# A change to a kernel

A Trainium2 kernel in raw Bass. Each change is traced through the code before it is run; then its result is given, and at the end why.

## The inputs

From the reference program:

~~~python
kernel_name = 'mk_adaln_d1_jaxref_r2_8eb56f'
_drawn_inputs = setup_inputs
def setup_inputs(seed: int=0):
    np.random.seed(seed)
    _w = jnp.asarray
    def _L0_attn_setup():
        import jax, jax.numpy as jnp
        import numpy as np
        DIM = 512
        EPS = 1e-12
        def _rmsnorm(x, gamma):
            norm = jnp.sqrt(jnp.sum(x * x, axis=-1, keepdims=True))
            scale = jnp.asarray(np.sqrt(x.shape[-1]), x.dtype)
            return x / jnp.maximum(norm, EPS) * scale * gamma
        key = jax.random.key(seed)
        k1, k2, k3 = jax.random.split(key, 3)
        b, n, d = (2, 2048, DIM)
        x = jax.random.normal(k1, (b, n, d), dtype=jnp.float32)
        w_qkva = jax.random.normal(k2, (3 * d, d), dtype=jnp.float32) * (1.0 / np.sqrt(d))
        gamma = jnp.ones((d,), dtype=jnp.float32)
        return {'x': x, 'gamma': gamma, 'w_qkva': w_qkva}
    _L0_attn_in = _L0_attn_setup()
    def _L0_ffn_setup():
        import jax, jax.numpy as jnp
        import numpy as np
        K = 2
        CAP_FACTOR = 1.25
        key = jax.random.key(seed)
        ks = jax.random.split(key, 6)
        B, T, C, H, E = (8, 1024, 512, 2048, 8)
        return {'x': jax.random.normal(ks[0], (B, T, C), dtype=jnp.float32), 'Wr': jax.random.normal(ks[1], (C, E), dtype=jnp.float32) * 0.02, 'W1': jax.random.normal(ks[2], (E, C, H), dtype=jnp.float32) * 0.02, 'b1': jax.random.normal(ks[3], (E, H), dtype=jnp.float32) * 0.02, 'W2': jax.random.normal(ks[4], (E, H, C), dtype=jnp.float32) * 0.02, 'b2': jax.random.normal(ks[5], (E, C), dtype=jnp.float32) * 0.02}
    _L0_ffn_in = _L0_ffn_setup()
    _L0_c = _w((lambda *s: np.random.randn(*s).astype(np.float32) * 0.05)(4, 512))
    _L0_wmod = _w((lambda *s: np.random.randn(*s).astype(np.float32) * 0.05)(512, 6 * 512) * 512 ** (-0.5))
    _d = {'L0_attn_x': _L0_attn_in['x'], 'L0_attn_gamma': _L0_attn_in['gamma'], 'L0_attn_w_qkva': _L0_attn_in['w_qkva'], 'L0_ffn_Wr': _L0_ffn_in['Wr'], 'L0_ffn_W1': _L0_ffn_in['W1'], 'L0_ffn_b1': _L0_ffn_in['b1'], 'L0_ffn_W2': _L0_ffn_in['W2'], 'L0_ffn_b2': _L0_ffn_in['b2'], 'L0_c': _L0_c, 'L0_wmod': _L0_wmod}
    _x0 = _d['L0_attn_x']
    _d['L0_attn_x'] = jax.random.normal(jax.random.fold_in(jax.random.key(seed), 1), (4, 2048, 512), dtype=_x0.dtype)
    del _x0
    return _d
def setup_inputs(seed=0):
    import zlib
    import numpy as np
    out = dict(_drawn_inputs(seed))
    spreads = {'L0_attn_gamma': (1.0, 0.2)}
    factors = {'L0_ffn_Wr': 4.154,
     'L0_ffn_W1': 4.39,
     'L0_ffn_b1': 8.0,
     'L0_ffn_W2': 3.63,
     'L0_ffn_b2': 26.619}
    for name, (base, spread) in spreads.items():
        noise = np.random.default_rng([zlib.crc32(name.encode()), seed]).standard_normal(out[name].shape)
        drawn = base * np.exp(spread * noise) if base else spread * noise
        out[name] = jnp.asarray(drawn.astype(out[name].dtype))
    for name, factor in factors.items():
        out[name] = (out[name] * factor).astype(out[name].dtype)
    return out
~~~

## The kernel

This version passes the check below. Parts that the changes do not touch are left out, as marked.

~~~python
from contextlib import ExitStack
import concourse.bass as bass
from concourse import mybir
ALU = mybir.AluOpType
ACT = mybir.ActivationFunctionType
AX = mybir.AxisListType.X
F32 = mybir.dt.float32
F16 = mybir.dt.float16
I32 = mybir.dt.int32
ABSMAX = bass.bass_isa.ReduceOp.absmax
P = 128
B, T, D = 4, 2048, 512
# ... lines 13 to 17 left out
CAP = int(T / E * 1.25)
# ... lines 19 to 24 left out
UNIT = 2 * CAP
UT = UNIT // P
# ... lines 27 to 54 left out
HALF = D // 2
# ... lines 56 to 66 left out
def build_program(nc, x, gamma, wq, wr, w1, b1, w2, b2, ct, wmod, out):
    xf = x.rearrange("b t d -> (b t) d")
    rows = nc.dram_tensor("slot_rows", [NSLOTS, ROW // 2], I32, kind="Internal").ap()
    mod_rows = nc.dram_tensor("mod_rows", [B, MODW], F32, kind="Internal").ap()
    with ExitStack() as ctx:
        def sb(name, shape, dt):
            return ctx.enter_context(nc.sbuf_tensor(name, shape, dt))
        def sem(name):
            return ctx.enter_context(nc.semaphore(name))
# ... lines 76 to 81 left out
        reg_e = sb("reg_e", [P, 15392], F32)
# ... lines 83 to 86 left out
        xbuf = reg_b[:, :].bitcast(F32).rearrange("p (s t d) -> p s t d", s=4, t=TB)
        wqs = reg_c[:, 0:8 * 3 * D].rearrange("p (s c e) -> p s c e", s=2, c=KC)
        xns = reg_c[:, 8 * 3 * D:8 * 3 * D + 16 * BLK].rearrange("p (u s c n) -> p u s c n", u=2, s=2, c=KC)
        wmod_hi = reg_b[:, :].bitcast(F32)[:, 2 * 2048:].rearrange("p (q n) -> p q n", q=2)
        areg = reg_a[:, :].bitcast(F32)
        h1 = areg[:, 0:TB * D].rearrange("p (t d) -> p t d", t=TB)
        xrow = areg[:, TB * D:2 * TB * D].bitcast(F16).rearrange("p (t n) -> p t n", t=TB)
        modr = areg[:, 2 * TB * D:2 * TB * D + MODW]
        junka = areg[:, 8192 - 3 * BLK // 2:8192].bitcast(mybir.dt.bfloat16).rearrange("p (u n) -> p u n", u=3)
        assert 2 * TB * D + MODW <= 8192 - 3 * BLK // 2
        at = [0]
        def part(words):
            at[0] += words
            return reg_e[:, at[0] - words:at[0]]
        h2 = part(TB * D).rearrange("p (t d) -> p t d", t=TB)
        row = part(2 * TB * ROW // 2).bitcast(F16).rearrange("p (u t n) -> p u t n", u=2, t=TB)
        sig = part(2 * BLK).rearrange("p (u n) -> p u n", u=2)
        scn = part(KC * BLK).rearrange("p (c n) -> p c n", c=KC)
        yT = part(KC * BLK).rearrange("p (c n) -> p c n", c=KC)
        mods = part(4 * D).rearrange("p (m d) -> p m d", m=4)
        h2T = part(8 * BLK // 2).bitcast(F16).rearrange("p (c n) -> p c n", c=8)
        rowf = row.rearrange("p u t n -> p (u t n)").bitcast(F32).rearrange("p (u t n) -> p u t n", u=2, t=TB)
        assert at[0] == 15392
        wq_raw = reg_e[:, 2 * TB * D:2 * TB * D + KC * 3 * D].rearrange("p (c e) -> p c e", c=KC)
        modt = reg_e[:, TB * D:TB * D + 2 * D]
        at[0] = 0
        xT = part(8 * UNIT).bitcast(F16).rearrange("p (u c n) -> p u c n", u=2, c=8)
        x_raw, x_mix = xT[:, 0, :, :], xT[:, 1, :, :]
        x32 = reg_e[:, 8736:8736 + 4 * UNIT].rearrange("p (c n) -> p c n", c=KC)
        part_of = reg_e[:, 8736:8736 + 8 * CAP].rearrange("p (u n) -> p u n", u=8)
        half_h = H // 2
        wide = half_h // 2
        stage_q = reg_d[:, 0:4 * half_h].rearrange("p (q c h) -> p q c h", q=4, c=2)
        w_11 = [w1s[s][:, 0:2, 0:half_h] for s in range(2)]
        w_12 = [w1s[s][:, 2:4, 0:half_h] for s in range(2)]
        w_22 = [w1s[s][:, 2:4, half_h:H] for s in range(2)]
        w_s3 = [w1s[s][:, 0:2, half_h:H] for s in range(2)]
        d16 = reg_d[:, 4 * half_h:].bitcast(F16).rearrange("p (w s c h) -> p w s c h", w=2, s=2, c=2)
        w_s1 = [d16[:, 0, s, :, :] for s in range(2)]
        w_s2 = [d16[:, 1, s, :, :] for s in range(2)]
# ... lines 127 to 134 stand in the diff
        s_sum = reg_d[:, 2048:4096].bitcast(F16).rearrange("p (g s c n) -> p g s c n", g=2, s=2, c=NP)
        t_sum3 = part16[:, 0:2048].bitcast(F16).rearrange("p (s c d) -> p s c d", s=2, c=NP)
        s_sum3 = mix32[:, 0:2048].bitcast(F16).rearrange("p (g s c n) -> p g s c n", g=2, s=2, c=NP)
        copy_1 = part16[:, 2048:2048 + 2 * HALF].rearrange("p (g d) -> p g d", g=2)
        copy_2 = mix32[:, 2048:2048 + 2 * HALF].rearrange("p (g d) -> p g d", g=2)
        rt = reg_e[:, 9248:9248 + 4 * CAP].rearrange("p (u n) -> p u n", u=4)
        b2t = reg_e[:, 11296:11296 + D]
        gbt = reg_e[:, 12320:12320 + 6 * D].rearrange("p (v k d) -> p v k d", v=2, k=3)
        late = reg_b[:, :].bitcast(F32)
        scn_late = late[:, 0:KC * BLK].rearrange("p (c n) -> p c n", c=KC)
        sig_late = late[:, KC * BLK:KC * BLK + 2 * BLK].rearrange("p (u n) -> p u n", u=2)
        def scn_of(n):
            return scn_late if n >= NB - 2 else scn
        def sig_of(n):
            return sig_late if n == NB - 1 else sig
        def xT_of(v):
            return xT0 if v == 0 else x_raw
        rowi = rowf.rearrange("p u t n -> p (u t n)").bitcast(I32).rearrange("p (u t n) -> p u t n", u=2, t=TB)
        gm = sb("gm", [P, 2, UT, 4], F32)
        gmi = gm[:, :, :, :].rearrange("p u t n -> p (u t n)").bitcast(I32).rearrange("p (u t n) -> p u t n", u=2, t=UT)
        zrow = sb("zrow", [P, ROW // 2], I32)
        zid = sb("zid", [P, 1], I32)
        ident32 = sb("ident32", [P, P], F32)
        upper = sb("upper", [P, P], F16)
        ones = sb("ones", [P, P], F16)
        junk = sb("junk", [P, 3, BLK], mybir.dt.bfloat16)
        cts = sb("cts", [P, KC, B], F32)
        csig = sb("csig", [P, KC, B], F32)
        silc = sb("silc", [P, KC, B], F32)
        gam = sb("gam", [P, KC], F32)
        gams = sb("gams", [P, KC], F32)
        gsc = sb("gsc", [P, KC], F32)
        wrr = sb("wrr", [P, KC, E], F32)
        wrs = sb("wrs", [P, 2, KC, E], F16)
        gaS = sb("gaS", [P, KC, B], F32)
        cga = sb("cga", [P, KC], F32)
        irT = sb("irT", [P, B], F32)
        ir = sb("ir", [P, 1], F32)
        shb = sb("shb", [P, B, 2], F32)
# ... lines 174 to 176 left out
        inv2 = sb("inv2", [P, 2, 3], F32)
# ... lines 178 to 224 left out
        meta = sb("meta", [P, 2, UT, 3], F32)
        midx = sb("midx", [P, 2, UT], I32)
        gt = sb("gt", [P, 3, UT], F32)
# ... lines 228 to 237 left out
        bank = [ctx.enter_context(nc.psum_tensor(f"bank{i}", [P, 512], F32)) for i in range(8)]
# ... lines 239 to 241 left out
        bank_h, bank_y = bank[0:4], [bank[4], bank[7]]
# ... lines 243 to 246 left out
        def tiles(v):
            return SHARED_TILES if shared(v) else tuple(range(UT))
        def out_bank(e, u, i):
            if shared(2 * e + u):
                return (bank_u[pairs_to(2 * e + 1) % 3], top[0], low[0], top[1], low[1])[i]
            return bank_y[i % 2]
# ... lines 253 to 255 left out
        def w2_part(r, c):
            return w2s[:, :, r * NP:(r + 1) * NP, c * HALF:(c + 1) * HALF]
# ... lines 258 to 348 left out
        s_gate = sem("s_gate")
        s_mm1 = sem("s_mm1")
        s_r = sem("s_r")
        s_hhi = sem("s_hhi")
        s_hlo = sem("s_hlo")
        s_fill = sems("s_fill", 4)
        s_rel = sems("s_rel", 4)
        s_nch = sem("s_nch")
        s_ahi = sem("s_ahi")
        s_alo = sem("s_alo")
        s_ssum = sem("s_ssum")
        s_shi = sem("s_shi")
        s_chi = sem("s_chi")
        s_x32 = sem("s_x32")
        s_thi = sem("s_thi")
        s_tlo = sem("s_tlo")
        s_p1 = sem("s_p1")
        s_p2 = sem("s_p2")
        s_p3 = sem("s_p3")
        s_p4 = sem("s_p4")
        s_p5 = sem("s_p5")
        s_p6 = sem("s_p6")
        s_p7 = sem("s_p7")
        s_r0 = sem("s_r0")
        s_r1c = sem("s_r1c")
        s_r2c = sem("s_r2c")
        s_q21 = sem("s_q21")
        s_c11 = sem("s_c11")
        s_c12 = sem("s_c12")
        s_c22 = sem("s_c22")
        s_h11 = sem("s_h11")
        s_h12 = sem("s_h12")
        s_h21 = sem("s_h21")
        s_h22 = sem("s_h22")
        s_l11 = sem("s_l11")
        s_l12 = sem("s_l12")
        s_l21 = sem("s_l21")
        s_l22 = sem("s_l22")
        s_mm2 = sem("s_mm2")
        s_yd = sem("s_yd")
        s_yo = sem("s_yo")
        s_add = sems("s_add", 2)
        s_ssum2 = sem("s_ssum2")
        s_tsum = sem("s_tsum")
        s_prod = sem("s_prod")
        s_copy = sem("s_copy")
        s_padd = sem("s_padd")
        s_passed = sem("s_passed")
        block = ctx.enter_context(nc.Block())
        def wait(eng, s, value):
            if isinstance(value, int) and value <= 0:
                return
            eng.wait_ge(s, value)
        def wait_alone(eng, s, value):
            wait(eng, s, value)
            eng.sem_inc(s_passed, 1)
        def attn_steps(step):
            for i in range(NB):
                step(i // 4, i % 4, i)
        def has(i, off):
            return 0 <= i + off < NB
        def rel(q, j, off):
            return q + (j + off) // 4, (j + off) % 4
        def rt_at(q, j):
            return (BPB * NRT + 1) * q + NRT * j + NRT + 1
        def tok(ap, n):
            return ap[bass.ds(n * BLK, BLK), :].rearrange("(t p) d -> p t d", p=P)
        def fill_max(e, which):
            return 8 * e - 6 + 2 * which
        def fill_w1(e):
            return 8 * e - 2 if e else 0
        def fill_w2(e):
            return 8 * e
        def pairs_to(v):
            return NP * (v - PLAIN)
        rows16 = rows.bitcast(F16)
        def slot_cols(v):
            return rows16[bass.ds(v * UNIT, UNIT), 0:2 * D]
        def slot_meta(v):
            return rows[bass.ds(v * UNIT, UNIT), META:META + 4].rearrange("(t p) n -> p t n", p=P)
        @block.sync
        def _(sp):
            def load_x(q, j):
                sp.dma_start(xbuf[:, j, :, :], tok(xf, 4 * q + j)).then_inc(s_x[j], 16)
# ... lines 433 to 534 left out
            def load_b(e):
# ... lines 536 to 538 left out
                wait(sp, s_yd, 2 * UT * e + 2)
                sp.dma_start(b2t, b2[e:e + 1, :].to_broadcast([P, D])).then_inc(s_b2, 16)
# ... lines 541 to 560 left out
            def load_gb():
                sp.wait_ge(s_lg, TB * NB)
                sp.wait_ge(s_h2, TB * NB)
                for v in range(2):
                    for k, (p0, p1, b) in ((0, (0, P, 0)), (1, (0, P // 2, 0)), (1, (P // 2, P, 1)), (2, (0, P, 1))):
                        sp.dma_start(gbt[p0:p1, v, k, :], mod_rows[2 * v + b:2 * v + b + 1, 5 * D:6 * D]
# ... lines 567 to 575 left out
                for k in range(2):
                    sp.wait_ge(s_send[k], 16 * 2 * TB * NB // 2)
                sp.wait_ge(s_xt, 16)
                load_unit(1, 1)
                bring_w1(0, fill_w1(0), 1)
                bring_w1(1, fill_max(1, 0), 0)
                for e in range(E):
                    if e > 0:
                        bring_w2(e, fill_w2(e), 1)
                        load_b(e)
                        next_unit(2 * e + 1)
                    if e + 1 < E:
                        if e > 0:
                            sp.wait_ge(s_prod, prod(e, 4, 1))
                            bring_w1(e + 1, fill_max(e + 1, 0), 0)
                        bring_w1(e + 1, fill_max(e + 1, 0), 1)
                        bring_w2(e + 1, fill_max(e + 1, 1), 0)
                        bring_w2(e + 1, fill_max(e + 1, 1), 1)
                        bring_w1(e + 1, fill_w1(e + 1), 0)
                        next_unit(2 * e + 2)
                        bring_w1(e + 1, fill_w1(e + 1), 1)
                        bring_w2(e + 1, fill_w2(e + 1), 0)
            turn_x(0, 0)
            load_x(0, 1)
            sp.wait_ge(s_zrow, 1)
            sp.dma_start(out[TOKENS:TOKENS + P, :], zrow[:, :].bitcast(F32)[:, 0:D]).then_inc(s_init, 16)
            sp.wait_ge(s_modmm, ROW_DONE[5])
            load_x(0, 2)
            load_x(0, 3)
            sp.wait_ge(s_dch, 10)
            sp.dma_start(mod_rows[:, 2 * D:5 * D], modr[0:B, 2 * D:5 * D]).then_inc(s_modw, 16)
            sp.dma_start(mod_rows[:, 6 * D:], modr[0:B, 6 * D:]).then_inc(s_modw, 16)
            sp.wait_ge(s_modw, 32)
            load_mod(0, 3, s_mb)
            sp.dma_start(shb[:, :, :], mod_rows[:, 6 * D:6 * D + 2].unsqueeze(0).to_broadcast([P, B, 2])).then_inc(s_shb, 16)
            attn_steps(step)
            experts()
            for h in range(2):
                i = 2 * UT - 1 + h
                sp.wait_ge(s_add[i % 2], 16 * (UT * (E - 1) + i // 2 + 1))
        @block.gpsimd
        def _(pool):
            g = nc.gpsimd
            g.memset(ident32[:, :], 0.0).then_inc(s_const, 1)
            g.memset(upper[:, :], 1.0).then_inc(s_const, 1)
            g.iota(idi[:, :], [[P, TB]], base=0, channel_multiplier=1).then_inc(s_const, 1)
            g.memset(zrow[:, :], 0).then_inc(s_const, 1)
            pool.wait_ge(s_const, 4)
            g.iota(zid[:, :], [[1, 1]], base=TOKENS, channel_multiplier=1).then_inc(s_const, 1)
            g.affine_select(out=ident32[:, :], in_=ident32[:, :], compare_op=ALU.not_equal, fill=1.0, base=0,
                            pattern=[[-1, P]], channel_multiplier=1).then_inc(s_const, 1)
            g.affine_select(out=upper[:, :], in_=upper[:, :], compare_op=ALU.is_ge, fill=0.0, base=-1,
                            pattern=[[1, P]], channel_multiplier=-1).then_inc(s_const, 1)
            g.memset(half[:, :], -0.5).then_inc(s_const, 1)
            g.memset(eps[:, :], 1e-5).then_inc(s_const, 1)
            g.memset(pmy[:, :], 0.0).then_inc(s_const, 1)
            pool.wait_ge(s_const, 10)
            def rstd1(n):
                wait(pool, s_var1, TB * n + TB)
                wait(pool, s_h1, TB * n)
                g.tensor_tensor(rs1[:, :], vs1[:, :], eps[:, :], ALU.add).then_inc(s_r1a, 1)
                wait(pool, s_r1a, n + 1)
                g.tensor_tensor(rs1[:, :], rs1[:, :], half[:, :], ALU.pow).then_inc(s_r1, 1)
            def rnorm1(n):
                wait_alone(pool, s_sq, TB * n + TB)
                wait_alone(pool, s_xlo, TB * n)
                g.tensor_scalar(rn1[:, :], ss1[:, :], 1e-24 / D / XSCALE ** 2, None, ALU.max).then_inc(s_rna, 1)
                wait(pool, s_rna, n + 1)
                g.tensor_tensor(rn1[:, :], rn1[:, :], half[:, :], ALU.pow).then_inc(s_rn, 1)
            def rstd2(n):
                wait(pool, s_var2, TB * n + TB)
                wait(pool, s_h2, TB * n)
                g.tensor_tensor(rs2[:, :], vs2[:, :], eps[:, :], ALU.add).then_inc(s_r2a, 1)
                wait(pool, s_r2a, n + 1)
                g.tensor_tensor(rs2[:, :], rs2[:, :], half[:, :], ALU.pow).then_inc(s_r2, 1)
            def step(q, j, i):
                n = 4 * q + j
                if has(i, 1):
                    rnorm1(n + 1)
                if has(i, -1):
                    rstd2(n - 1)
                if has(i, -2):
                    pq, pj = rel(q, j, -2)
                    wait_alone(pool, s_rt, rt_at(pq, pj) + NRT + (pj == BPB - 1))
                    wait_alone(pool, s_init, 16 * (2 * E * (pq + 1) + 1))
                    for k in range(2):
                        for t in range(TB):
                            g.indirect_dma_start(
                                out=rows, out_offset=bass.IndirectOffsetOnAxis(ap=sli[:, pj % 2, k, t:t + 1], axis=0),
                                in_=rowi[:, pj % 2, t, :], in_offset=None, bounds_check=NSLOTS - 1,
                                oob_is_err=False).then_inc(s_send[pj % 2], 16)
                if has(i, 2):
                    rstd1(n + 2)
            def all_max(e, which):
                if e == 0:
                    wait_alone(pool, s_wch, 16)
                    src = wmx[:, 5:6]
                else:
                    wait_alone(pool, s_nch, NLINK * (e - 1) + (8 if which else 3))
                    src = wm[:, which, 9:10]
                g.partition_all_reduce(wmg[:, which:which + 1], src, P, ABSMAX).then_inc(s_wall, 1)
            rstd1(0)
            rnorm1(0)
            rstd1(1)
            attn_steps(step)
            def scatter(n):
                q, j = n // 4, n % 4
                wait_alone(pool, s_rt, rt_at(q, j) + NRT + (j == BPB - 1))
                for k in range(2):
                    for t in range(TB):
                        g.indirect_dma_start(
                            out=rows, out_offset=bass.IndirectOffsetOnAxis(ap=sli[:, j % 2, k, t:t + 1], axis=0),
                            in_=rowi[:, j % 2, t, :], in_offset=None, bounds_check=NSLOTS - 1,
                            oob_is_err=False).then_inc(s_send[j % 2], 16)
            rstd2(NB - 1)
            g.partition_all_reduce(pmy[:, 1:2], pmy[:, 0:1], P, ABSMAX).then_inc(s_warm, 1)
            all_max(0, 1)
            scatter(NB - 2)
            scatter(NB - 1)
            for k in range(4):
                pool.wait_ge(s_out[k], 16 * BPB)
            for e in range(E):
                for u in range(2):
                    if e + 1 < E and u == 1:
                        all_max(e + 1, 0)
                        all_max(e + 1, 1)
                    for i0, t in enumerate(tiles(2 * e + u)):
                        i = UT * u + i0
                        if i == 0:
                            for h in range(2):
                                wait(pool, s_add[h], 16 * UT * e)
                        if e == E - 1 and i == 2 * UT - 1:
                            pool.wait_ge(s_midh, 1)
                            for h in range(2):
                                wait_alone(pool, s_yo, 2 * UT * e + i + 1 + h)
# ... lines 711 to 723 stand in the diff
            act.sem_inc(s_hhi, 4)
            act.wait_ge(s_small, 48)
            a.activation(csig[:, :, :], cts[:, :, :], ACT.Sigmoid).then_inc(s_csig, 1)
            def stats1(q, j):
                n = 4 * q + j
                wait(act, s_x[j], 16 * (q + 1))
                for t in range(TB):
                    if t < 2:
                        wait(act, s_var1, TB * (n - 1) + t + 3)
                    else:
                        wait(act, s_sum1, TB * n + t - 1)
                    a.activation(junka[:, t % 2, :], xbuf[:, j, t, :], ACT.Copy,
                                 accum_out=sum1[:, t:t + 1]).then_inc(s_sum1, 1)
                wait(act, s_sum1, TB * n + TB)
                wait(act, s_a1, TB * n)
                a.activation(nm1[:, 0, :], sum1[:, :], ACT.Copy, scale=-1.0 / D).then_inc(s_nm1, 1)
                a.activation(nm1[:, 1, :], sum1[:, :], ACT.Copy, scale=-(float(D) ** -1.5)).then_inc(s_nm1, 1)
                wait(act, s_nm1, 2 * n + 2)
                wait(act, s_r1, n)
                for t in range(TB):
                    if t >= 2:
                        wait(act, s_var1, TB * n + t - 1)
                    a.activation(junka[:, t % 2, :], xbuf[:, j, t, :], ACT.Square, bias=nm1[:, 1, t:t + 1],
                                 scale=float(D) ** -0.5, accum_out=vs1[:, t:t + 1]).then_inc(s_var1, 1)
            def square(n):
                wait(act, s_rn, n)
                for t in range(TB):
                    wait(act, s_h1, TB * n + t + 1)
                    wait(act, s_sq, TB * n + t - 1)
                    dst = junka[:, 2, :] if t % 2 == 0 else junk[:, 0, :]
                    a.activation(dst, h1[:, t, :], ACT.Square, scale=float(D) ** -0.5 / XSCALE,
                                 accum_out=ss1[:, t:t + 1]).then_inc(s_sq, 1)
            def hi1(n):
                wait(act, s_xn, 16 * TB * n)
                wait(act, s_rn, n + 1)
                for t in range(TB):
                    a.activation(xrow[:, t, 0:D], h1[:, t, :], ACT.Copy, scale=rn1[:, t:t + 1]).then_inc(s_xhi, 1)
            def mean2(q, j):
                n = 4 * q + j
# ... lines 763 to 848 left out
            def w_hi_quarter(e, which, c):
# ... lines 850 to 853 left out
                else:
                    wait(act, s_mm2, 2 * UT * e + 1)
# ... lines 856 to 928 left out
            def w2_hi(e, k):
# ... lines 930 to 932 left out
                wait(act, s_mm2, 2 * UT * e + 1)
# ... lines 934 to 960 left out
            def copy_p1(e, g):
                wait(act, s_prod, prod(e, 5, g))
                wait(act, s_yd, 2 * UT * e + 2)
                a.activation(top[g][:, 0:HALF], low[g][:, 0:HALF], ACT.Copy).then_inc(s_copy, 1)
            def copy_p6(e, g):
# ... lines 966 to 969 left out
                a.activation(copy_1[:, g, :], low[g][:, 0:HALF], ACT.Copy).then_inc(s_copy, 1)
            def copy_p7(e, g):
                wait(act, s_prod, prod(e, 7, g))
                wait(act, s_padd, padd(e, 1, g))
                a.activation(copy_2[:, g, :], low[g][:, 0:HALF], ACT.Copy).then_inc(s_copy, 1)
# ... lines 975 to 1005 left out
        def _(dve):
# ... lines 1007 to 1012 left out
            dve.sem_inc(s_rt, NRT + 1)
            dve.sem_inc(s_hlo, 4)
            dve.sem_inc(s_yd, 2)
# ... lines 1016 to 1029 left out
            def apply1(q, j, part):
                n = 4 * q + j
                if part == 0:
# ... lines 1033 to 1036 left out
                    for t in range(TB):
                        v_.scalar_tensor_tensor(h1[:, t, :], xbuf[:, j, t, :], nm1[:, 0, t:t + 1], mods[:, 1, :],
                                                ALU.add, ALU.mult).then_inc(s_a1, 1)
                else:
# ... lines 1041 to 1043 left out
                    for t in range(TB):
                        wait(dve, s_a1, TB * n + t + 1)
                        v_.scalar_tensor_tensor(h1[:, t, :], h1[:, t, :], rs1[:, t:t + 1], mods[:, 0, :],
                                                ALU.mult, ALU.add).then_inc(s_h1, 1)
# ... lines 1048 to 1052 left out
            def apply2(q, j, part):
                n = 4 * q + j
                if part == 0:
# ... lines 1056 to 1059 left out
                    for t in range(TB):
                        v_.scalar_tensor_tensor(h2[:, t, :], xbuf[:, j, t, :], nm2[:, 0, t:t + 1], mods[:, 3, :],
                                                ALU.add, ALU.mult).then_inc(s_a2, 1)
                else:
                    wait(dve, s_r2, n + 1)
                    for t in range(TB):
                        wait(dve, s_a2, TB * n + t + 1)
                        v_.scalar_tensor_tensor(h2[:, t, :], h2[:, t, :], rs2[:, t:t + 1], mods[:, 2, :],
                                                ALU.mult, ALU.add).then_inc(s_h2, 1)
            def add_y(n, j, t):
                wait(dve, s_t2, TB * n + t + 1)
                wait(dve, s_nm2, 2 * n)
                v_.scalar_tensor_tensor(xbuf[:, j, t, :], turn_bank(n, t)[:, :], 1.0, xbuf[:, j, t, :],
                                        ALU.mult, ALU.add, accum_out=sum2[:, t:t + 1]).then_inc(s_x2, 1)
            def pow2(lk, mx, ex, s_out, i_out):
                lk(v_.tensor_scalar(mx, mx, TINY, None, ALU.max))
                lk(v_.tensor_scalar(ex.bitcast(I32), mx.bitcast(I32), EXPONENT, None, ALU.bitwise_and))
                lk(v_.tensor_scalar(s_out.bitcast(I32), ex.bitcast(I32), -1.0, float((254 + KEXP) << 23),
                                    ALU.mult, ALU.add))
                lk(v_.tensor_scalar(i_out.bitcast(I32), ex.bitcast(I32), float(-(KEXP << 23)), None, ALU.add))
# ... lines 1080 to 1085 left out
            def gate(m):
# ... lines 1087 to 1090 left out
                link(v_.scalar_tensor_tensor(gsrc, modt[0:B, 0:D], -1.0, modt[0:B, D:2 * D], ALU.add, ALU.mult))
# ... lines 1092 to 1097 left out
            v_.tensor_scalar(modr[0:B, D:2 * D], bank[MOD_BANK[1]][0:B, :], 1.0, None, ALU.add).then_inc(s_mrow1, 1)
# ... lines 1099 to 1158 left out
            def mix(q, j, c):
# ... lines 1160 to 1166 left out
                v_.tensor_tensor_scan(scn_of(n)[:, c, :], sig_of(n)[:, c % 2, :], bank_kv[c % 2][:, :],
                                      0.0 if j == 0 else scn_of(n - 1)[:, c, BLK - 1:BLK],
                                      ALU.mult, ALU.add).then_inc(s_scn, 1)
# ... lines 1170 to 1187 left out
            def route_choose(q, j):
# ... lines 1189 to 1194 left out
                lk(v_.tensor_tensor(lgs[:, :, :], both[:, :, 0, :], lgs[:, :, :], ALU.add))
# ... lines 1196 to 1200 left out
                lk(v_.scalar_tensor_tensor(dlg2[:, :, :], oh[:, 0, :, :], -BIG, dlg[:, :, :], ALU.mult, ALU.add))
# ... lines 1202 to 1206 left out
                lk(v_.tensor_tensor(mh[:, :, :], oh[:, 0, :, :], oh[:, 1, :, :], ALU.add))
            def route_place(q, j):
# ... lines 1209 to 1213 left out
                lk(v_.scalar_tensor_tensor(wgt[:, :, :], eqt[:, :, :], FAR, pos, ALU.mult, ALU.add))
# ... lines 1215 to 1217 left out
                lk(v_.tensor_reduce(rv[:, 4, :], prb[:, :, :], AX, ALU.add))
# ... lines 1219 to 1221 left out
                lk(v_.tensor_reduce(slf[:, :, :], wsl[:, :, :, :], AX, ALU.add))
# ... lines 1223 to 1225 left out
                lk(v_.tensor_scalar(rowf[:, j % 2, :, META + 2], rv[:, 1, :], -1.0, float(E), ALU.mult, ALU.add))
                if j == BPB - 1:
                    lk(v_.tensor_scalar(cb[:, :], cb[:, :], CAP / P, None, ALU.add))
                    lk(v_.tensor_copy(cm[:, :], cb[:, :]))
                    lk(v_.tensor_scalar(lim[:, :], lim[:, :], float(CAP), None, ALU.add))
                else:
                    lk(v_.tensor_reduce(cs[:, :], mh[:, :, :].rearrange("p t e -> p e t"), AX, ALU.add))
                    lk(v_.tensor_tensor(cm[:, :], cm[:, :], cs[:, :], ALU.add))
                ids = rowf[:, j % 2, :, META + 3]
                lk(v_.tensor_scalar(ids, ids, float(2 * BLK), None, ALU.add))
            def step(q, j, i):
# ... lines 1237 to 1298 left out
                if i == 0:
# ... lines 1300 to 1302 left out
                    for u in range(2):
                        v_.tensor_scalar(rowf[:, u, :, META + 3], idf[:, :], float((u - 2) * BLK), None,
                                         ALU.add).then_inc(s_cd, 1)
# ... lines 1306 to 1322 left out
                    lk(5, v_.tensor_reduce(wmx[:, 6:7], b1r[:, :], AX, ALU.max, apply_absolute_value=True))
                    lk(6, v_.tensor_scalar(wmx[:, 4:5], wmx[:, 6:7], shmax[:, 0:1], None, ALU.mult))
                else:
                    wait(dve, s_wch, WLINKS * e + 11 * which + 4)
                lk(7 - 2 * which, v_.tensor_reduce(wmx[:, 5:6], wmx[:, 0:5 - which], AX, ALU.max))
                return 7 - 2 * which
            def w_scale_tail(e, which, k0):
                k = [k0]
                def lk(ins):
                    k[0] += 1
                    w_link(e, which, k[0], ins)
                wait(dve, s_wall, 2 * e + which + 1)
                pow2(lk, wmg[:, which:which + 1], wex[:, which:which + 1], wsc[:, which:which + 1],
                     wis[:, which:which + 1])
                if which == 1:
                    v_.tensor_scalar(inv2[:, :, :], ishk[:, :, :], wis[:, 0:1], wis[:, 1:2],
                                     ALU.mult, ALU.mult).then_inc(s_inv, 1)
            def pm_reduce():
                dve.wait_ge(s_pmt, 1)
                v_.tensor_reduce(pmx[0:1, 0:1], bank[7][0:1, 384:512], AX, ALU.max).then_inc(s_pm, 1)
            def pm_copy():
                dve.wait_ge(s_pmt, 2)
                v_.tensor_copy(wmg[:, 0:1], bank[7][:, 300:301]).then_inc(s_wall, 1)
            def b1_scale(e):
                if e > 0 and 2 * e == PLAIN:
                    dve.wait_ge(s_hhi, 2 * HC * PLAIN + 4)
                wait(dve, s_h21, pairs_to(2 * e))
                for b in range(B):
                    ins = v_.tensor_scalar(b1s[:, b, :], b1r[:, :], wsc[:, 0:1], shb9[:, b:b + 1], ALU.mult, ALU.mult)
                ins.then_inc(s_b1s, 1)
            def w_lo(e, which, c):
                wait(dve, s_whi, 8 * e + 4 * which + c + 1)
                if which == 0:
                    hi, lo = w1s[0][:, c, :], w1s[1][:, c, :]
                else:
                    hi, lo = (w2s[:, s, 4 * c:4 * c + 4, :].rearrange("p c d -> p (c d)") for s in range(2))
                if e == 0 and which == 1 and c == 0:
                    for k in range(4):
                        dve.wait_ge(s_out[k], 16 * BPB)
                v_.scalar_tensor_tensor(lo, stage[:, c, :], wsc[:, which:which + 1], hi,
                                        ALU.mult, ALU.subtract).then_inc(s_wlo, 1)
            def take_meta(e, u):
                wait(dve, s_g[u], 16 * (e + 1))
                v_.tensor_copy(midx[:, u, :], gm[:, u, :, 3])
                v_.tensor_copy(meta[:, u, :, :], gm[:, u, :, 0:3]).then_inc(s_meta, 1)
            def last_index():
                dve.wait_ge(s_g[1], 16 * E)
                for h in range(2):
                    v_.tensor_scalar(midf[:, h:h + 1], gm[:, 1, UT - 1, 3:4], 2.0, float(h), ALU.mult,
                                     ALU.add).then_inc(s_midf, 1)
                dve.wait_ge(s_midf, 2)
# ... lines 1374 to 1392 stand in the diff
                kind = 0 if t < 2 else 1 if t == 2 else 2
                wait(dve, s_mm2, 2 * UT * e + i + 2)
                wait(dve, s_gate, 7 * e + 3 * u + 3)
                if u == 0 and i0 == 0:
# ... lines 1397 to 1407 stand in the diff
                if i == 0:
                    for t in range(TB):
                        add_y(n, j, t)
                if i == 3:
                    apply2(q, j, 0)
                if i == 6:
                    apply2(q, j, 1)
                if i == 8:
                    lo2(n, j)
                if i == 10:
                    route_choose(q, j - 1)
                if i == 15:
                    route_place(q, j - 1)
                if i == 21:
                    route_choose(q, j)
                if i == 27:
                    route_place(q, j)
            attn_steps(step)
            take_meta(0, 0)
            def n_link(e, k, ins):
                ins.then_inc(s_nch, 1)
                wait(dve, s_nch, NLINK * (e - 1) + k)
            def max_piece(e, which, k):
                f, q = k // 4, k % 4
                wait(dve, s_fill[q], 16 * (fill_max(e, which) + f + 1))
                v_.tensor_reduce(wm[:, which, k:k + 1], stage_q[:, q, :, :].rearrange("p c h -> p (c h)"), AX, ALU.max,
                                 apply_absolute_value=True).then_inc(s_rel[q], 1)
            def scale_head(e, which):
                for q in range(4):
                    wait(dve, s_rel[q], fill_max(e, which) + 2)
                if which == 0:
                    wait(dve, s_b1, 16 * (e + 1))
                    n_link(e, 1, v_.tensor_reduce(wm[:, 0, 10:11], b1r[:, :], AX, ALU.max, apply_absolute_value=True))
                    n_link(e, 2, v_.tensor_scalar(wm[:, 0, 8:9], wm[:, 0, 10:11], shmax[:, 0:1], None, ALU.mult))
                    n_link(e, 3, v_.tensor_reduce(wm[:, 0, 9:10], wm[:, 0, 0:9], AX, ALU.max))
                else:
                    n_link(e, 8, v_.tensor_reduce(wm[:, 1, 9:10], wm[:, 1, 0:8], AX, ALU.max))
            def scale_tail(e, which):
                k = [8 if which else 3]
                def lk(ins):
# ... lines 1448 to 1452 left out
            def pair_step(v, p, k):
                n = pairs_to(v) + p
                if k == SLOT_C11:
                    wait(dve, s_r0, n + 1)
                    wait(dve, s_p2, n + 1)
                    v_.scalar_tensor_tensor(part_of[:, n % 2, :], bank_p2[:, 0:CAP], HID_SHIFT, part_of[:, n % 2, :],
                                            ALU.mult, ALU.add).then_inc(s_c11, 1)
# ... lines 1460 to 1463 left out
                if k == SLOT_C22:
                    wait(dve, s_p5, n + 1)
                    wait(dve, s_r2c, n + 1)
                    v_.scalar_tensor_tensor(part_of[:, 5 + n % 2, :], bank_v[n % 2][:, 0:CAP], HID_SHIFT,
                                            part_of[:, 5 + n % 2, :], ALU.mult, ALU.add).then_inc(s_c22, 1)
# ... lines 1469 to 1477 left out
                if k == SLOT_C12:
                    wait(dve, s_r1c, n + 1)
                    wait(dve, s_p3, n + 1)
                    v_.scalar_tensor_tensor(part_of[:, 2 + n % 3, :], bank_v[n % 2][:, 0:CAP], HID_SHIFT,
                                            part_of[:, 2 + n % 3, :], ALU.mult, ALU.add).then_inc(s_c12, 1)
# ... lines 1483 to 1499 left out
            def sums(e, f):
# ... lines 1501 to 1506 left out
                v_.tensor_tensor(q3, q2, q3, ALU.add).then_inc(s_ssum, 1)
# ... lines 1508 to 1517 left out
            def x_sums(v):
# ... lines 1519 to 1529 left out
                v_.tensor_tensor(x32[:, :, :], x_raw[:, 0:KC, :], x_raw[:, KC:2 * KC, :], ALU.add).then_inc(s_x32, 1)
# ... lines 1531 to 1541 left out
            def plain_unit(u):
                for i in range(2 * HC):
                    hb, b = i // 2, i % 2
                    cols = slice(b * CAP, (b + 1) * CAP)
                    wait(dve, s_hhi, 2 * HC * u + i + 5)
                    v_.tensor_tensor(hid[:, 1, hb, cols], rt[:, i % 4, :], hid[:, 0, hb, cols],
# ... lines 1548 to 1578 left out
            def hid_sum(e, k, g):
                done = pairs_to(2 * e + 1)
                dst = s_sum[:, g, :, :, :]
                if k == 1:
# ... lines 1583 to 1586 left out
                    ins = v_.tensor_tensor(dst, hid_part(g, 1, 0), hid_part(g, 1, 1), ALU.add)
# ... lines 1588 to 1599 left out
            def add_12(e, g):
                wait(dve, s_copy, copied(e, 1, g))
                v_.tensor_tensor(top[g][:, HALF:D], low[g][:, HALF:D], copy_1[:, g, :], ALU.add).then_inc(s_padd, 1)
            def add_22(e, g):
                wait(dve, s_copy, copied(e, 2, g))
                v_.tensor_tensor(low[g][:, HALF:D], low[g][:, HALF:D], copy_2[:, g, :], ALU.add).then_inc(s_padd, 1)
# ... lines 1606 to 1678 left out
            for e in range(E):
                if e > 0:
                    wait(dve, s_nch, NLINK * e)
                    wait(dve, s_yd, 2 * UT * e + 2)
                    v_.tensor_scalar(inv2[:, :, :], ishk[:, :, :], wis[:, 0:1], wis[:, 1:2],
                                     ALU.mult, ALU.mult).then_inc(s_inv, 1)
                for u in range(2):
                    v = 2 * e + u
                    wait(dve, s_meta, v + 1)
                    v_.scalar_tensor_tensor(gt[:, 0, :], meta[:, u, :, 2], ecur[:, 0:1], meta[:, u, :, 0],
                                            ALU.is_equal, ALU.mult).then_inc(s_gate, 1)
                    v_.scalar_tensor_tensor(gt[:, 1, :], meta[:, u, :, 2], ecur[:, 0:1], meta[:, u, :, 1],
                                            ALU.not_equal, ALU.mult).then_inc(s_gate, 1)
                    wait(dve, s_gate, 7 * e + 3 * u + 2)
                    v_.tensor_tensor(gt[:, 2, :], gt[:, 0, :], gt[:, 1, :], ALU.add).then_inc(s_gate, 1)
# ... lines 1694 to 1710 left out
                v_.tensor_scalar(ecur[:, :], ecur[:, :], 1.0, None, ALU.add).then_inc(s_gate, 1)
                wait(dve, s_gate, 7 * e + 7)
        @block.tensor
        def _(pe):
            mm, tr = nc.tensor.matmul, nc.tensor.transpose
            pe.sem_inc(s_mm2, 1)
# ... lines 1717 to 1783 left out
            def qkv(q, j, c, kind):
                n = 4 * q + j
                dst = (bank_a, bank_kv[c % 2], bank_q[c % 2])[kind]
                if kind == 0:
                    wait(pe, s_sig, KC * n + c)
                elif kind == 1:
# ... lines 1790 to 1792 left out
                e0 = (2 - kind) * D + c * P
                if c == 0 and kind == 0:
                    wait(pe, s_xn, 16 * TB * (n + 1))
                if n == 0 and c == 0 and kind == 1:
                    pe.wait_ge(s_modc2, 5)
                first = n == 0 and c == 0 and kind == 0
# ... lines 1799 to 1888 left out
            def pair_step(v, p, k):
                n = pairs_to(v) + p
                u_bank, v_bank = bank_u[n % 3], bank_v[n % 2]
                if k == SLOT_P1:
# ... lines 1893 to 1895 left out
                    if p == 0 and shared(v - 1):
                        wait(pe, s_yd, UT * v - 2)
# ... lines 1898 to 1901 left out
                if k == SLOT_P2:
                    wait(pe, s_c11, n)
                    if p == 0 and shared(v - 1):
                        wait(pe, s_yd, UT * v)
# ... lines 1906 to 1909 left out
                if k == SLOT_P5:
                    wait(pe, s_c12, n - 1)
                    if p == 0 and shared(v - 1):
                        wait(pe, s_yd, UT * v + 2)
# ... lines 1914 to 1922 left out
            def second_layer(v):
                e, u = v // 2, v % 2
                for t in range(UT):
                    i = UT * u + t
                    wait(pe, s_yd, 2 * UT * e + i + 1)
                    if v == 2 * E - 1 and t == UT - 1:
                        for h in range(2):
                            wait(pe, s_yd, 2 * UT * e + i + 1 + h)
                            for k in range(HC):
                                for hs, ws in ((0, 0), (0, 1), (1, 0)):
                                    ins = mm(bank_y[(i + h) % 2][:, 0:HALF], hid[:, hs, k, t * P:(t + 1) * P],
                                             w2s[:, ws, k, h * HALF:(h + 1) * HALF],
# ... lines 1935 to 1942 left out
                    for k in range(HC):
# ... lines 1944 to 1952 left out
                        for hs, ws in ((0, 0), (0, 1), (1, 0)):
                            ins = mm(bank_y[i % 2][:, :], hid[:, hs, hc, t * P:(t + 1) * P], w2s[:, ws, hc, :],
# ... lines 1955 to 1964 left out
            def rest_chunks(v, j0, j1):
                e, n = v // 2, pairs_to(v + 1)
                dst = out_bank(e, 0, 0)
# ... lines 1968 to 1985 left out
            def second_layer_shared(v):
                e, n = v // 2, pairs_to(v + 1)
                left, right = slice(0, HALF), slice(HALF, D)
# ... lines 1989 to 2036 left out
def kernel(**inputs):
# ... lines 2038 to 2055 left out
    args = [nc.dram_tensor(f"in_{k}", a.shape, mb.dt.from_np(a.dtype), kind="ExternalInput").ap() for k, a in laid.items()]
    out = nc.dram_tensor("out_0_dram", (TOKENS + P, D), mb.dt.float32, kind="ExternalOutput").ap()
# ... lines 2058 to 2060 left out
~~~

## The check

Each version is built for the chip and then run in the instruction-level simulator with its race detector on. The run must end, and the outputs must be finite and agree with the reference within bounds. A version can fail by a data race, a semaphore race, a deadlock, NaN or inf, wrong values, a read of memory that it has not written, or a refusal by the build. The simulator fills memory that was never written with NaN and refuses most reads of bytes that still belong to an earlier tile. The race detector takes semaphore waits and drains, with what follows from them, as order. Queue order serves between TensorE's matmuls and transposes, except in the row-tile case below; on another engine it does not order a compute instruction's write after an earlier compute instruction's read, whatever the distance. It also counts as data races, when nothing orders them, two engines on one PSUM bank and 32-partition quadrant, reads included; two matmuls from different row tiles of one tiling mode into one bank and quadrant; and two Pool instructions in which different Q7 cores both read or both write the same 16 partitions, the cores being counted from each operand's start partition. A wait on an engine's compute instruction covers its earlier compute instructions. Most reads of SBUF or PSUM bytes last written under another tensor's name are refused, padding included.

## Change 1, to the kernel above

~~~diff
--- before.py
+++ after.py
@@ -127,8 +127,7 @@
         w_s4 = [reg_e[:, 5120:5120 + half_h].bitcast(F16).rearrange("p (c h) -> p c h", c=2),
                 reg_e[:, 8224:15392].rearrange("p (c n) -> p c n", c=2)[:, :, 0:half_h // 2].bitcast(F16)]
         xT0 = reg_e[:, 6176:6176 + 4 * UNIT].bitcast(F16).rearrange("p (c n) -> p c n", c=8)
-        yv = reg_e[:, 6176:6176 + 2 * D].rearrange("p (u d) -> p u d", u=2)
-        yo = reg_e[:, 6176 + 2 * D:6176 + 4 * D].rearrange("p (u d) -> p u d", u=2)
+        yo = reg_e[:, 6176:6176 + 4 * D].rearrange("p (u d) -> p u d", u=4)
         part16 = reg_e[:, 8736:8736 + 8 * CAP]
         mix32 = x_mix.rearrange("p c n -> p (c n)").bitcast(F32)
         t_sum = reg_d[:, 0:2048].bitcast(F16).rearrange("p (s c d) -> p s c d", s=2, c=NP)
@@ -711,13 +710,13 @@
                                 g.indirect_dma_start(
                                     out=out.rearrange("t (h d) -> (t h) d", h=2),
                                     out_offset=bass.IndirectOffsetOnAxis(ap=midh[:, h:h + 1], axis=0),
-                                    in_=yo[:, i % 2, h * HALF:(h + 1) * HALF], in_offset=None,
+                                    in_=yo[:, (2 * UT * e + i) % 4, h * HALF:(h + 1) * HALF], in_offset=None,
                                     compute_op=ALU.add).then_inc(s_add[(i + h) % 2], 16)
                             continue
                         wait_alone(pool, s_yo, 2 * UT * e + i + 1)
                         g.indirect_dma_start(
                             out=out, out_offset=bass.IndirectOffsetOnAxis(ap=midx[:, u, t:t + 1], axis=0),
-                            in_=yo[:, i % 2, :], in_offset=None, compute_op=ALU.add).then_inc(s_add[i % 2], 16)
+                            in_=yo[:, (2 * UT * e + i) % 4, :], in_offset=None, compute_op=ALU.add).then_inc(s_add[i % 2], 16)
         @block.scalar
         def _(act):
             a = nc.scalar
@@ -1374,19 +1373,20 @@
                 v_.tensor_copy(midh[:, :], midf[:, :]).then_inc(s_midh, 1)
             def last_output(e, u, t):
                 i = UT * u + t
+                n = 2 * UT * e + i
                 wait(dve, s_gate, 7 * e + 3 * u + 3)
-                for h in range(2):
-                    wait(dve, s_add[h], 16 * (UT * e + i // 2))
+                wait(dve, s_add[n % 2], 16 * (n // 2 - 1))
                 for h in range(2):
                     cols = slice(h * HALF, (h + 1) * HALF)
                     wait(dve, s_mm2, 2 * UT * e + i + 2 + h)
-                    v_.scalar_tensor_tensor(yv[:, i % 2, cols], bank_y[(i + h) % 2][:, 0:HALF], inv2[:, u, 2:3],
+                    v_.scalar_tensor_tensor(yo[:, n % 4, cols], bank_y[(i + h) % 2][:, 0:HALF], inv2[:, u, 2:3],
                                             b2t[:, cols], ALU.mult, ALU.add).then_inc(s_yd, 1)
                     wait(dve, s_yd, 2 * UT * e + i + 3 + h)
-                    v_.scalar_tensor_tensor(yo[:, i % 2, cols], yv[:, i % 2, cols], gt[:, 2, t:t + 1],
+                    v_.scalar_tensor_tensor(yo[:, n % 4, cols], yo[:, n % 4, cols], gt[:, 2, t:t + 1],
                                             gbt[:, u, 2, cols], ALU.mult, ALU.mult).then_inc(s_yo, 1)
             def outputs(e, u, i0, t):
                 i = UT * u + i0
+                n = 2 * UT * e + i
                 if e == E - 1 and i == 2 * UT - 1:
                     last_output(e, u, t)
                     return
@@ -1397,11 +1397,11 @@
                     wait(dve, s_inv, e + 1)
                     wait(dve, s_b2, 16 * (e + 1))
                     dve.wait_ge(s_gb, 16 * 8)
-                v_.scalar_tensor_tensor(yv[:, i % 2, :], out_bank(e, u, i)[:, :], inv2[:, u, kind:kind + 1], b2t,
+                wait(dve, s_add[n % 2], 16 * (n // 2 - 1))
+                v_.scalar_tensor_tensor(yo[:, n % 4, :], out_bank(e, u, i)[:, :], inv2[:, u, kind:kind + 1], b2t,
                                         ALU.mult, ALU.add).then_inc(s_yd, 1)
                 wait(dve, s_yd, 2 * UT * e + i + 3)
-                wait(dve, s_add[i % 2], 16 * (UT * e + i // 2))
-                v_.scalar_tensor_tensor(yo[:, i % 2, :], yv[:, i % 2, :], gt[:, 2, t:t + 1], gbt[:, u, kind, :],
+                v_.scalar_tensor_tensor(yo[:, n % 4, :], yo[:, n % 4, :], gt[:, 2, t:t + 1], gbt[:, u, kind, :],
                                         ALU.mult, ALU.mult).then_inc(s_yo, 1)
             def last_block(i):
                 n, q, j = NB - 1, B - 1, BPB - 1
~~~

### Trace

1. The hunks in order.
 - Hunk 1 removes `yv` (words 6176 to 7199 of `reg_e`, two slots). It widens `yo` from two slots at 7200 to four slots of 512 words at 6176 to 8223.
 - Hunk 2 changes the Pool scatters: the source slot `i % 2` becomes `(2 * UT * e + i) % 4`. The semaphore `s_add[i % 2]` stays.
 - Hunk 3, in `last_output`, introduces `n`. The waits on both `s_add` become one wait on `s_add[n % 2]` at `16 * (n // 2 - 1)`, and both vector operations work in `yo[:, n % 4, cols]`.
 - Hunk 4, in `outputs`, moves the `s_add` wait ahead of the first operation with the same new value. Both operations work in `yo[:, n % 4, :]`.

2. Space and aliases. CAP = int(2048 / 8 * 1.25) = 320 with E = 8, so UNIT = 640, UT = 5 and 2 * UT = 10. The new `yo` ends at 6176 + 2048 = 8224, exactly where old `yo` ended and where the second piece of `w_s4` begins. `xT0` (6176 to 8735) overlaps `yv` and `yo` in both versions. The first write to any of these bytes still follows `wait(dve, s_mm2, 2 * UT * e + i + 2)`. For tile 0 that needs a second-layer matmul to be finished, and that matmul consumes hidden values computed from `xT0`. Every access goes through the same tensor `reg_e`, so no name changes. The footprint is the same.

3. Does the in-place rewrite break the read after write on the Vector engine? The first operation writes `yo[:, n % 4, :]` and increments `s_yd`. Then `wait(dve, s_yd, 2 * UT * e + i + 3)` comes before the second operation reads the slot. With the initial `dve.sem_inc(s_yd, 2)`, tile n brings the count to n + 3, which matches. Input and output of the second operation are the same access pattern in fp32, element for element, with two SBUF tensor inputs and a per-partition scalar, as before. In `last_output`, h = 1 waits for 10e + i + 4, and its own increment makes that value. This closes on the `s_yd` waits.

4. Do producer and consumer name the same slot? Vector uses n % 4 with n = 10e + i. Pool uses `(2 * UT * e + i) % 4` with `i = UT * u + i0` from the same enumeration. For e = 1, i = 0, both give slot 2. For the last tile n = 79, both give slot 3. `wait_alone(pool, s_yo, 2 * UT * e + i + 1)` admits scatter n once n + 1 second operations have finished. The indices agree. Since 10e is even, `i % 2` equals `n % 2`, so the semaphore chosen also agrees.

5. Is the threshold large enough as a count? Slot n % 4 was last used by scatter n - 4. Among scatters of its parity, scatter n - 4 has index n//2 - 2, so n//2 - 1 of them must be complete, which is 16 * (n//2 - 1). For n = 0 to 3 the value is at most 0 and `wait` returns at once, which is right for unused slots. For n = 4 the value is 16, for n = 6 it is 32, and for n = 79 it is 608. As a count of whole scatters it is right if they complete in order.

6. Can increments other than those of scatter n - 4 fill the count? This depends on which scatters of one parity may be in flight together. Formerly the second operation of tile n waited for `s_add[i % 2]` at 16 * (UT * e + i // 2), that is 16 * (n//2). Every earlier scatter of the parity had then landed before `s_yo` could admit scatter n, so each semaphore had at most one scatter in flight. Now follow e = 0:
 - Tile 0 passes, and scatter 0 is issued, adding to `s_add[0]`.
 - Tile 1 passes, and scatter 1 is issued on `s_add[1]`.
 - Tile 2 has threshold 16 * (1 - 1) = 0, so there is no wait. `s_yo` reaches 3 and Pool issues scatter 2 on `s_add[0]`. Pool waited only for `s_yo`; its `s_add` waits stand under `if i == 0` and have value 0 for e = 0.
 - Tile 4 waits for `s_add[0]` >= 16, with scatters 0 and 2 both possibly outstanding.

7. Does anything order scatter 2 after scatter 0? Both leave the Pool queue, but the Trainium skill's DMA page says that completion is not FIFO per issuing engine. It also says that a DMA's 16 increments come from engines that finish independently, and that two DMAs in flight sharing one semaphore let a threshold pass before the earlier one has landed. So 16 can be made of, say, ten increments of scatter 0 and six of scatter 2. Slot 0 is then overwritten by tile 4's first operation while scatter 0 may still be reading it. No printed line between the two scatters waits for the first: Pool has `wait_alone(pool, s_yo, ...)`, and at u = 1 the `all_max` calls, which wait on `s_nch`.

8. Is this confined to the start? At e = 1, Pool's i = 0 wait requires both semaphores at 80. Scatter 10 is therefore issued only after scatters 0 to 9 have landed. Tile 10 waits for 64 while scatters 6 and 8 may be pending together; this is ambiguous in the same way. Tile 12 waits for 80, the full count of scatters 0 to 8, and scatter 10 is issued only once 80 is reached, so that one is clean. Tile 14 waits for 96 with scatters 10 and 12 both possibly open, so it is ambiguous again. For n = 79, 608 of `s_add[1]` is awaited while scatters 75 and 77 may both be pending. The pattern recurs in each expert. Lines 1694 to 1710, which hold the driving loop around `outputs`, are left out; no order from there is assumed.

9. Remaining places. The final SP wait uses totals: i = 9 gives `s_add[1]` >= 16 * 40 and i = 10 gives `s_add[0]` >= 16 * 41. Even tiles give 40 scatters plus the h = 1 half of the last tile, and odd tiles give 39 plus the h = 0 half, so both waits are full counts and unambiguous. Pool's expert-boundary waits are full counts too. No threshold exceeds what will be produced: each new value is lower than the old, so the move ahead of the first operation creates no cycle. The PSUM banks are still released by `s_yd` after the same reader.

10. Weighing. Addresses, slot counts and the in-place read hold. The fault is the semaphore: four buffers share two completion counters, and the intermediate thresholds can be met by increments of either of two scatters in flight. It is structural from tile 4 of the first expert, whatever the timing values turn out to be. The overwrite of a slot still being read is its consequence and ranks second; with completion in issue order the values would be right, so wrong numbers rank below. The forecast is a semaphore race, reported at the `s_add` wait in `outputs`. The remaining doubt is whether the detector credits the Pool queue with ordered completions, or an unseen line separates the scatters.

Verdict before the run: it fails with a semaphore race (chance of passing: 17 in 100).

### Result

The version failed with a semaphore race.

~~~text
SemaphoreRace: DVE (I-9727) waits for semaphore $247 s_add0 >= 16, which can be met by Pool (I-2045) (incremented it to 16) and also by Pool (I-2055) (incremented it to 32): on hardware the wait may pass after either.
~~~

## Trying a fix

Steps 6 and 7 found it: I-9727 is tile 4's wait on `s_add0` >= 16, and I-2045 and I-2055 are likely scatters 0 and 2. Pool must finish one scatter per semaphore before issuing its successor; waiting there preserves the four slots and needs no new semaphore.

~~~diff
--- before.py
+++ after.py
@@ -704,4 +704,5 @@
                             for h in range(2):
                                 wait(pool, s_add[h], 16 * UT * e)
+                        wait_alone(pool, s_add[i % 2], 16 * (UT * e + i // 2))
                         if e == E - 1 and i == 2 * UT - 1:
                             pool.wait_ge(s_midh, 1)
~~~

Scatter 2 now follows Pool's wait for 16, so it is ordered after the increments that tile 4 counts. The same holds in every expert, and the wait before the branch covers the last halves. Pool waits only for scatters already issued, so no cycle appears. The risk is a left-out `take_meta` call that relied on the old, higher Vector waits to protect `midx`. That could expose a data race, but passing is more likely. Chance of passing: 74 in 100.

The patched version failed with a data race.

~~~text
RaceCondition: Single-core race (core 0)
WRITE(midx) without proper synchronization with prior op READ(midx) that updates s_add1 to 32, but this WRITE only waited on s_add1 >= 16.
Prior Instruction I-2066 :  PL DMACopy out=[dt.float32@out_0_dram_set:[[512, 8320], [1, 512]]] in=[dt.float32@reg_e_set+7712:[[15392, 128], [1, 512]], dt.int32@midx_set+3:[[10, 128], [1, 1]], R[Pool_last_index_2064]] queue=qPoolDynamic mode=Copy oob_is_err=True cce_op=AluOpType.add single_packet=False ant_dge_precooked=False  update:S[s_add1]+=16
Current Instruction I-10153 : DVE TensorCopy wait:S[s_g0]>=32 out=[dt.int32@midx_set:[[10, 128], [1, 5]]] in=[dt.float32@gm_set+3:[[40, 128], [4, 5]]] 
~~~

### A second try, on top of the first

The semaphore race is gone; the data race that it hid now shows. I-2066 reads words 7712 onward, slot 3, and brings `s_add1` to 32, so it is scatter 3, which takes row indices from `midx`. I-10153 waits for `s_g0` >= 32: it is `take_meta(1, 0)`, which rewrites `midx[:, 0, :]`. Before change 1, tile 5 made Vector wait for `s_add1` >= 32 and tile 6 for `s_add0` >= 48. The lower thresholds of change 1 are 16 and 32, so that protection fell away. Four slots still justify those thresholds; the reuse of `midx` needs its own wait. Before `take_meta(e, u)`, N = UT * (2 * e + u - 1) scatters must have landed, (N + 1) // 2 on `s_add[0]` and N // 2 on `s_add[1]`. This also covers u = 1 and scatter 4. The call sites are left out.

~~~diff
--- before.py
+++ after.py
@@ -1363,4 +1363,6 @@
                                         ALU.mult, ALU.subtract).then_inc(s_wlo, 1)
             def take_meta(e, u):
+                for h in range(2):
+                    wait(dve, s_add[h], 16 * ((UT * (2 * e + u - 1) + 1 - h) // 2))
                 wait(dve, s_g[u], 16 * (e + 1))
                 v_.tensor_copy(midx[:, u, :], gm[:, u, :, 3])
~~~

For e = 1, u = 0 the waits are 48 and 32, covering scatters 0 to 4; for u = 1 both are 80. At e = 0 they vanish. Later scatters on each semaphore follow Pool's own wait, so the counts stay unambiguous. A deadlock would need a call before the old unit's tiles are done, which the passing version likely excludes. Another left-out dependence on the old waits is the remaining risk. Chance of passing: 86 in 100.

The patched version passed the check.

The run confirms both hunks together; the second was not tested alone, and nothing was run on a chip. Both faults are cured and the four slots stay. Given up is any overlap of ordinary scatters n - 2 and n. "the wait before the branch covers the last halves" is false for h = 1: that half uses `s_add[0]`, where scatter 78 may be open; only SP's full count follows. "The call sites are left out" is too broad: `take_meta(0, 0)` is printed, and only the places of the later calls were guessed at. That the old waits protected `midx` is therefore inferred from the message and from the passing version.

## Why change 1 failed

A wait names a scatter only if later increments on its semaphore are ordered after the wait, or after the increments that it counts. The lowered waits gave neither. Before the change, `16 * (UT * e + i // 2)` on Vector held back `s_yo`, and so each ordinary scatter, until the earlier ones of its parity had landed.

The second rule: a scatter reads its row indices from `midx` as well as its data from `yo`, so rewriting either needs that scatter's completion. The old waits protected both. Four slots lengthened the life of a `yo` slot, but `midx` still has one set per `u`, which `take_meta` overwrites for the next expert.

A chip could be harmed: the Trainium skill's DMA page says that the 16 increments come from engines finishing independently, and that two DMAs sharing one semaphore let a wait pass early. Slot 0 could be rewritten while scatter 0 reads it (not run).

The trace in hindsight. Steps 6 and 7 decided it, and they hold on the two thresholds and the missing order between the scatters. Step 6's "at most one scatter in flight" for the old code overlooks the last tile: its h = 1 half goes to `s_add[0]` after a wait for only 39 scatters there, so scatter 78 may still be open, and only the final full count follows. The recount in steps 8 and 9 holds: 64 at tile 10, 80 at tile 12, 96 at tile 14, 608 at n = 79, and final totals of 40 and 41. The first result settles the doubt in step 10: neither Pool queue order nor an unseen line separates the two scatters for the checker. Step 2 rests partly on unprinted matmul lines for the use of `xT0`. The trace did not follow `midx`, which the scatters read as offsets and `take_meta` rewrites; step 10's list of what holds therefore missed a second fault, which the first try's run showed. The patched version has a wait for each.

To carry over. When a DMA buffer gets more slots and its reuse wait is lowered accordingly, count how many DMAs may then be in flight on each completion semaphore; with two, an intermediate multiple of 16 does not identify the earlier one. Then list everything else that the old wait protected, such as the index tile that the DMA reads.
